# A change to a kernel

A Trainium2 kernel in Tile for eight cores. Each change is traced through the code before it is run; then its result is given, and at the end why.

## The inputs

From the reference program:

~~~python
kernel_name = 'mk_recurrent_d1_jaxref_r8_9c4b99'
~~~

The reference program's inputs, by name, type and shape, before any split over the cores:

~~~text
L0_attn_u: bfloat16 [2, 1024, 512]
L0_attn_Lambda_ri: bfloat16 [64, 2]
L0_attn_p_ri: bfloat16 [64, 2]
L0_attn_q_ri: bfloat16 [64, 2]
L0_attn_Vc_ri: bfloat16 [64, 64, 2]
L0_attn_Ct_ri: bfloat16 [1, 64, 2]
L0_attn_Bp: bfloat16 [64, 1]
L0_attn_D: bfloat16 [1]
L0_attn_log_step: bfloat16 [1]
L0_ffn_w1: bfloat16 [1376, 512]
L0_ffn_w3: bfloat16 [1376, 512]
L0_ffn_w2: bfloat16 [512, 1376]
L0_ffn_lora_A1: bfloat16 [16, 512]
L0_ffn_lora_B1: bfloat16 [1376, 16]
L0_ffn_lora_A3: bfloat16 [16, 512]
L0_ffn_lora_B3: bfloat16 [1376, 16]
L0_ffn_lora_A2: bfloat16 [16, 1376]
L0_ffn_lora_B2: bfloat16 [512, 16]
~~~

## The kernel

This version passes the check below.

~~~python
import math
import ml_dtypes
import numpy as np
import concourse.bass as bass
import concourse.tile as tile
from concourse import mybir
from concourse.libnrt import (
    PhysicalAddress,
    get_dma_mask_from_physical,
    logical_to_physical_core_id,
)
F32 = mybir.dt.float32
BF16 = mybir.dt.bfloat16
ALU = mybir.AluOpType
ACTF = mybir.ActivationFunctionType
AX = mybir.AxisListType
ENG = mybir.EngineType
DIM, HID, R, NST, L = 512, 1376, 16, 64, 512
U32 = mybir.dt.uint32
SEG = 172
NWARM = 9
GROUP = [list(range(8))]
def input_shard_spec():
    return {"L0_attn_u": ("core_a", ("core_b", "hbm"), None)}
def _tables():
    l = np.arange(L)
    al = np.pi * l / L
    c, sn = np.cos(al), np.sin(al)
    c[L // 2] = 0.0
    cs = np.stack([c, sn]).reshape(2, 2, L // 2).transpose(1, 0, 2)
    cs = np.repeat(cs.reshape(2, L), 64, axis=0).astype(np.float32)
    r = np.arange(128)[:, None, None]
    u = np.arange(4)[None, ::-1, None]
    k = np.arange(4)[None, None, :]
    w = np.exp(1j * np.pi * (128 * k + r) / L) * np.exp(1j * np.pi * k * u / 2)
    w = w * np.exp(2j * np.pi * r * u / L) / L
    wre = np.stack([w.real, -w.imag], axis=-1)
    wim = np.stack([w.imag, w.real], axis=-1)
    wz = np.concatenate([wre, wim], axis=1).reshape(128, 64)
    cr = np.cos(np.pi * (128 * np.arange(4)[None, :] + np.arange(128)[:, None]) / L)
    ph = 2 * np.pi * np.arange(128)[:, None] * np.arange(128)[None, ::-1] / 128
    two = np.zeros((128, 128))
    two[0:64] = np.tile(np.eye(64), (1, 2))
    tab = np.concatenate([cr, wz, two], axis=1).astype(np.float32)
    dft = np.concatenate([np.cos(ph), -np.sin(ph)], axis=1).astype(np.float32)
    return tuple(np.ascontiguousarray(a) for a in (tab, dft, cs))
def kernel(tc: tile.TileContext, ins: dict, outs: list) -> None:
    nc = tc.nc
    V, S, G, PE = nc.vector, nc.scalar, nc.gpsimd, nc.tensor
    x_d = ins["L0_attn_u"][0]
    out_d = outs[0].rearrange("b t d -> (b t) d")
    w1, w3, w2 = ins["L0_ffn_w1"], ins["L0_ffn_w3"], ins["L0_ffn_w2"]
    eye = np.eye(128)
    tab_n, dft_n, cs_n = _tables()
    tab_d = nc.inline_tensor(tab_n, name="tab_r")
    dft_d = nc.inline_tensor(dft_n, name="tab_dft")
    cs_d = nc.inline_tensor(cs_n, name="tab_cs")
    id_d = nc.inline_tensor(
        np.concatenate([eye, eye[::-1]], axis=1).astype(ml_dtypes.bfloat16), name="tab_id"
    )
    kpad = nc.dram_tensor("kpad", [1, 128 + L], BF16)
    with (
        tc.sbuf_pool(name="keep", bufs=1) as kp,
        tc.sbuf_pool(name="work", bufs=3) as wk,
        tc.psum_pool(name="ph", bufs=2) as ph,
        tc.psum_pool(name="po", bufs=1) as po,
        tc.psum_pool(name="pt", bufs=2) as pt,
    ):
        def dap(t, off, ap):
            v = t[tuple([slice(0, 1)] + [slice(None)] * (len(t.shape) - 1))]
            return bass.AP(tensor=v.tensor, offset=v.offset + off, ap=ap)
        x = kp.tile([128, 2, DIM], BF16, name="x")
        idj = kp.tile([128, 256], BF16, name="idj")
        ident = idj[:, 0:128]
        x1 = [kp.tile([128, 8, 256], BF16, name=f"x1_{t}") for t in range(2)]
        x1.append(kp.tile([128, 4, 256], BF16, name="x1_2"))
        x3 = [kp.tile([128, 8, 256], BF16, name=f"x3_{t}") for t in range(2)]
        x3.append(kp.tile([128, 4, 256], BF16, name="x3_2"))
        xr = kp.tile([128, 4, 256], BF16, name="xr")
        x2 = kp.tile([128, 17, 348], BF16, name="x2")
        aa = kp.tile([128, DIM], BF16, name="aa")
        bs = [kp.tile([32, 4, 2, 4, R], BF16, name=f"bs{i}") for i in range(2)]
        bl = [kp.tile([44, 8, R], BF16, name=f"bl{i}") for i in range(2)]
        bb = kp.tile([32, 5, 4, 2, 2, 32], BF16, name="bb")
        br = kp.tile([64, 8, 2, 2, 32], BF16, name="br")
        b2 = kp.tile([128, 4, R], BF16, name="b2")
        prm = kp.tile([NST, 4, 2], BF16, name="prm")
        vc = kp.tile([NST, NST, 2], BF16, name="vc")
        bp = kp.tile([NST, NST], BF16, name="bp")
        ls = kp.tile([NST, 1], BF16, name="ls")
        dsk = kp.tile([1, 1], BF16, name="dsk")
        tab = kp.tile([128, 196], F32, name="tab")
        dft = kp.tile([128, 256], F32, name="dft")
        cs = kp.tile([128, L], F32, name="cs")
        def ldw(eng, xt, w, t):
            for n in range(2):
                for a2 in range(2):
                    p = 64 * n + 32 * a2
                    if t < 2:
                        src = dap(w, (2 * t + n) * DIM + 256 * a2,
                                  [[4 * DIM, 32], [SEG * DIM, 8], [1, 256]])
                    else:
                        src = dap(w, (SEG * n + 128) * DIM + 256 * a2,
                                  [[DIM, 32], [2 * SEG * DIM, 4], [1, 256]])
                    eng.dma_start(out=xt[p : p + 32], in_=src)
        def late(i):
            G.dma_start(
                out=bl[i][:], in_=dap(ins[LB[i]], 128 * R, [[R, 44], [SEG * R, 8], [1, R]])
            )
        LB = ("L0_ffn_lora_B1", "L0_ffn_lora_B3")
        mh = kp.tile([128, 1], F32, name="mh")
        zer = kp.tile([128, 1], F32, name="zer")
        wz = kp.tile([128, 512], BF16, name="wz")
        zro = kp.tile([1, 128], BF16, name="zro")
        xn = kp.tile([128, 2, DIM], BF16, name="xn")
        xnT = [kp.tile([128, 4, 256], BF16, name=f"xnT{i}") for i in range(2)]
        xnS = kp.tile([128, 4, 256], BF16, name="xnS")
        low = kp.tile([128, 2, 256], BF16, name="low")
        lowt = kp.tile([128, 2, 256], F32, name="lowt")
        mk2 = kp.tile([128, 2], F32, name="mk2")
        aT = kp.tile([128, 4, 128], BF16, name="aT")
        bT = kp.tile([128, 6, 128], BF16, name="bT")
        gT = kp.tile([128, 6, 2, 256], BF16, name="gT")
        y1 = [kp.tile([128, 4, 4, 32, 2], BF16, name=f"y1_{t}") for t in range(5)]
        y3 = [kp.tile([128, 4, 4, 32, 2], BF16, name=f"y3_{t}") for t in range(5)]
        yr = kp.tile([128, 4, 4, 32, 2], BF16, name="yr")
        y2f = kp.tile([128, 2, 2, 17, 32, 2], BF16, name="y2f")
        y2b = kp.tile([128, 3, 17, 32], BF16, name="y2b")
        b2x = kp.tile([128, 4, 4, 32], BF16, name="b2x")
        b2T = kp.tile([128, DIM], BF16, name="b2T")
        s_sb = kp.tile([128, 2, L], BF16, name="s_sb")
        low2 = kp.tile([128, 256], BF16, name="low2")
        ops = [po.tile([128, DIM], F32, name=f"op{t}") for t in range(2)]
        order = tc.manual_schedule()
        order.__enter__()
        nc.sync.dma_start(out=x[:, 0, :], in_=x_d[0:128, :])
        S.dma_start(out=x[:, 1, :], in_=x_d[128:256, :])
        nc.sync.dma_start(out=idj[:], in_=id_d[:, :])
        V.memset(zer[:], 0.0)
        V.memset(wz[:], 0.0)
        V.memset(mh[:], -0.5)
        V.memset(mk2[:], 0.0)
        for i in range(2):
            for n in range(2):
                V.memset(mk2[64 * n + 32 * i : 64 * n + 32 * i + 32, i : i + 1], 2.0)
        V.memset(bb[:], 0.0)
        G.memset(aa[0:64], 0.0)
        SY = nc.sync
        ldw(SY, x1[0], w1, 0)
        ldw(SY, x3[0], w3, 0)
        for i, nm in enumerate(("L0_ffn_lora_A1", "L0_ffn_lora_A3")):
            SY.dma_start(out=aa[32 * i : 32 * i + R, :], in_=ins[nm][:, :])
        for i in range(2):
            SY.dma_start(
                out=bs[i][:].rearrange("j a n t r -> j (a n) (t r)"),
                in_=dap(ins[LB[i]], 0, [[4 * R, 32], [SEG * R, 8], [1, 4 * R]]),
            )
        ldw(SY, x1[1], w1, 1)
        ldw(SY, x3[1], w3, 1)
        SY.dma_start(out=tab[:], in_=tab_d[:, :])
        SY.dma_start(out=cs[:], in_=cs_d[:, :])
        def ldp(i, nm):
            G.dma_start(out=prm[:, i, :], in_=dap(ins["L0_attn_" + nm], 0, [[2, NST], [1, 2]]))
        ldp(0, "Lambda_ri")
        ldp(1, "p_ri")
        ldp(2, "Ct_ri")
        S.activation(out=zro[:], in_=wz[0:1, 0:128], func=ACTF.Silu)
        S.copy(out=xr[:].rearrange("p a d -> p (a d)")[:, 0:512], in_=wz[:])
        S.copy(out=xr[:].rearrange("p a d -> p (a d)")[:, 512:1024], in_=wz[:])
        S.copy(out=bT[:, 5], in_=wz[:, 0:128])
        S.copy(out=x2[:, 16, 0:348], in_=wz[:, 0:348])
        brf = br[:].rearrange("p a b c d -> p (a b c d)")
        for h in range(2):
            S.copy(out=brf[:, 512 * h : 512 * h + 512], in_=wz[0:64, :])
        S.copy(out=x2[:, 0:16, 344:348], in_=wz[:, 0:64].rearrange("p (a d) -> p a d", d=4))
        def ld2(a):
            SY.dma_start(
                out=x2[32 * a : 32 * a + 32, 0:16, 0:344],
                in_=w2[:, 344 * a : 344 * (a + 1)].rearrange("(b j) o -> j b o", j=32),
            )
        ld2(0)
        ldw(SY, x1[2], w1, 2)
        ld2(1)
        ldw(SY, x3[2], w3, 2)
        ld2(2)
        for a in range(4):
            SY.dma_start(
                out=x2[32 * a : 32 * a + R, 16, 0:344],
                in_=ins["L0_ffn_lora_A2"][:, 344 * a : 344 * (a + 1)],
            )
        ld2(3)
        SY.dma_start(out=dft[:], in_=dft_d[:, :])
        for i, w in enumerate((w1, w3)):
            for a2 in range(2):
                for n in range(2):
                    p = 64 * i + 32 * a2 + 16 * n
                    SY.dma_start(
                        out=xr[p : p + 12],
                        in_=dap(w, (SEG * n + 160) * DIM + 256 * a2,
                                [[DIM, 12], [2 * SEG * DIM, 4], [1, 256]]),
                    )
        def warm(k, n):
            for i in range(k):
                PE.matmul(ops[0][:, 0:n], lhsT=wz[:, 0:128], rhs=wz[:, 0:n], start=True, stop=True)
        warm(8, 512)
        mvs, rss, ves = [], [], []
        for t in range(2):
            mvs.append(wk.tile([128, 2], F32, name="mv"))
            rss.append(wk.tile([128, 1], F32, name="rs"))
            ves.append(wk.tile([128, 1], F32, name="ve"))
        def stats(t):
            st = wk.tile([128, 6], F32, name="st")
            V.bn_stats(out=st[:], in_=x[:, t, :])
            return st
        def rstd(t, st):
            V.bn_aggr(out=mvs[t][:], in_=st[:])
            V.tensor_scalar_add(out=ves[t][:], in0=mvs[t][:, 1:2], scalar1=1e-5)
            G.tensor_tensor(out=rss[t][:], in0=ves[t][:], in1=mh[:], op=ALU.pow)
        def norm(t):
            V.tensor_scalar(
                out=xn[:, t, :], in0=x[:, t, :], scalar1=mvs[t][:, 0:1], scalar2=rss[t][:],
                op0=ALU.subtract, op1=ALU.mult,
            )
        rstd(0, stats(0))
        G.dma_start(out=vc[:], in_=ins["L0_attn_Vc_ri"][:, :, :])
        st1 = stats(1)
        norm(0)
        rstd(1, st1)
        norm(1)
        def flip(y, xt):
            V.transpose(
                y[:].rearrange("p q a j e -> p q a (j e)").bitcast(U32),
                xt.bitcast(U32).rearrange("p a (i q) -> p q a i", q=4),
            )
        def fl(y, xs, u):
            flip(y[u], xs[u // 2][:, slice(u % 2, 8, 2) if u < 4 else slice(0, 4), :])
        G.dma_start(out=bp[:], in_=dap(ins["L0_attn_Bp"], 0, [[0, NST], [1, NST]]))
        ldp(3, "q_ri")
        G.dma_start(out=ls[:], in_=dap(ins["L0_attn_log_step"], 0, [[0, NST], [1, 1]]))
        G.dma_start(out=dsk[:], in_=dap(ins["L0_attn_D"], 0, [[1, 1], [1, 1]]))
        T2 = [slice(0, 128), slice(128, 256)]
        FT = slice(0, 256)
        tps = []
        for t in range(2):
            for h in range(2):
                pool, nm = (ph, "hp") if t and h else (pt, "tp")
                tp = pool.tile([128, 4, 128], BF16, name=nm)
                tps.append(tp)
                for k in range(4):
                    for n in range(2):
                        PE.transpose(
                            tp[64 * n : 64 * n + 64, k, :], xn[:, t, 4 * h + k : DIM : 8], ident
                        )
            for h in range(2):
                S.copy(out=xnT[h][:, :, T2[t]], in_=tps[2 * t + h][:])
        fl(y1, x1, 0)
        fl(y3, x3, 0)
        s4 = S4(nc, kp, pt, prm, vc, bp, ls, dsk, cs, tab, dft, kpad, idj[:, 128:256])
        s4.vb()
        S.copy(out=aa[64:128], in_=aa[0:64])
        fl(y1, x1, 1)
        fl(y3, x3, 1)
        s4.params()
        def mk_aT():
            ap = pt.tile([128, 4, 128], BF16, name="tp")
            for k in range(4):
                for n in range(2):
                    PE.transpose(ap[64 * n : 64 * n + 64, k, :], aa[:, 4 * n + k : DIM : 8], ident)
            S.copy(out=aT[:], in_=ap[:])
        def mk_bT():
            tp = pt.tile([128, 4, 128], BF16, name="tp")
            for g in range(4):
                for a in range(4):
                    PE.transpose(
                        tp[:, g, 32 * a : 32 * a + 32],
                        bb[:, g, a].rearrange("j n i r -> j (n i r)"), idj[0:32, 0:32],
                    )
            S.copy(out=bT[:, 0:4], in_=tp[:])
        def mk_bT2():
            tp = pt.tile([128, 128], BF16, name="tp")
            tr = pt.tile([128, 128], BF16, name="tp")
            for a in range(4):
                PE.transpose(
                    tp[:, 32 * a : 32 * a + 32],
                    bb[:, 4, a].rearrange("j n i r -> j (n i r)"), idj[0:32, 0:32],
                )
            for m in range(8):
                PE.transpose(
                    tr[:, 16 * m : 16 * m + 12],
                    br[32:44, m].rearrange("j n i r -> j (n i r)"), idj[32:44, 32:44],
                )
            S.copy(out=bT[:, 4], in_=tp[:])
            S.copy(
                out=bT[:, 5].rearrange("p (m j) -> p m j", j=16)[:, :, 0:12],
                in_=tr[:].rearrange("p (m j) -> p m j", j=16)[:, :, 0:12],
            )
        def mk_low():
            lps = [pt.tile([128, 256], F32, name="tp") for _ in range(2)]
            for k in range(4):
                for n in range(2):
                    q = slice(64 * n, 64 * n + 64)
                    PE.matmul(
                        lps[n][:], lhsT=aT[q, k, :], rhs=xnT[n][q, k, :], start=k == 0, stop=k == 3,
                        tile_position=(64 * n, 0),
                    )
            for i in range(2):
                S.mul(out=lowt[:, i], in_=lps[0][:], mul=mk2[:, i : i + 1])
            def fin():
                for i in range(2):
                    V.scalar_tensor_tensor(
                        out=low[:, i], in0=lps[1][:], scalar=mk2[:, i : i + 1], in1=lowt[:, i],
                        op0=ALU.mult, op1=ALU.add,
                    )
            return fin
        def main(hp, y, i, ts=FT, st=None):
            st = i == 0 if st is None else st
            for k in range(8):
                for n in range(2):
                    q = slice(64 * n, 64 * n + 64)
                    PE.matmul(
                        hp[:, n, i, ts], lhsT=y[q, k // 2, :, :, k % 2].rearrange("p a j -> p (a j)"),
                        rhs=xnT[k // 4][q, k % 4, ts], start=k == 0 and st, stop=False, tile_position=(64 * n, 0),
                        skip_group_check=True,
                    )
        def lora(hp, g, n, i, m, ts):
            p = slice(64 * n, 64 * n + 64)
            PE.matmul(
                hp[:, n, m, ts], lhsT=bT[p, 2 * (g % 2) + g // 2 if g < 4 else g, :], rhs=low[p, i, ts], start=False, stop=True,
                tile_position=(64 * n, 0), skip_group_check=True,
            )
        def acts(hp, u, ts, e):
            sg = wk.tile([128, 2, 256], BF16, name="sg")
            h3 = wk.tile([128, 2, 256], BF16, name="h3")
            if u < 5:
                S.activation(out=sg[:, :, ts], in_=hp[:, :, 0, ts], func=ACTF.Silu)
                S.copy(out=h3[:, :, ts], in_=hp[:, :, 1, ts])
                return lambda: e.tensor_tensor(
                    out=gT[:, u, :, ts], in0=h3[:, :, ts], in1=sg[:, :, ts], op=ALU.mult
                )
            S.activation(out=sg[:, 0, ts], in_=hp[:, 0, 0, ts], func=ACTF.Silu)
            return lambda: V.tensor_tensor(
                out=gT[:, 5, 0, ts], in0=hp[:, 1, 0, ts], in1=sg[:, 0, ts], op=ALU.mult
            )
        hps = {}
        def loras(u, ts=FT, e=V):
            hp = hps[u]
            if u < 5:
                for i in range(2):
                    for n in range(2):
                        lora(hp, u, n, i, i, ts)
            else:
                for n in range(2):
                    lora(hp, u, n, n, 0, ts)
            return acts(hp, u, ts, e)
        def new(u):
            hps[u] = ph.tile([128, 2, 2, 256], F32, name="hp")
        def xns(t):
            tp = pt.tile([128, 4, 128], BF16, name="tp")
            for k in range(4):
                PE.transpose(tp[:, k, :], xn[:, t, 128 * k : 128 * k + 128], ident)
            S.copy(out=xnS[:, :, t * 128 : (t + 1) * 128], in_=tp[:])
        xf = x2[:].bitcast(U32)
        def flip2(v, k):
            V.transpose(
                y2f[:, v, k].rearrange("p b j e -> p b (j e)").bitcast(U32),
                xf[:, :, 86 * v + k : 86 * v + k + 64 : 2],
            )
        new(0)
        main(hps[0], y1[0], 0, T2[0])
        main(hps[0], y3[0], 1, T2[0])
        main(hps[0], y1[0], 0, T2[1], False)
        main(hps[0], y3[0], 1, T2[1])
        mk_aT()
        for i in range(2):
            for n in range(2):
                S.copy(
                    out=bb[:, 0:4, :, n, i, 0:R],
                    in_=bs[i][:].rearrange("j a v (h n) r -> j n (v h) a r", n=2)[:, n],
                )
        mlow = mk_low()
        mk_bT()
        xf = x2[:].bitcast(U32)
        def flip2(v, k):
            V.transpose(
                y2f[:, v, k].rearrange("p b j e -> p b (j e)").bitcast(U32),
                xf[:, :, 86 * v + k : 86 * v + k + 64 : 2],
            )
        new(1)
        main(hps[1], y1[1], 0)
        s4.replicate()
        main(hps[1], y3[1], 1)
        fl(y1, x1, 2)
        fl(y1, x1, 3)
        fl(y3, x3, 2)
        fl(y3, x3, 3)
        mlow()
        s4.grid_a()
        m0 = loras(0)
        s4.square()
        m1 = loras(1, e=G)
        fl(y1, x1, 4)
        m0()
        s4.grid_b()
        fl(y3, x3, 4)
        s4.grid_c()
        G.dma_start(out=kpad[0:1, L : L + 128], in_=zro[:])
        for i in range(2):
            late(i)
        G.dma_start(out=b2[:], in_=ins["L0_ffn_lora_B2"].rearrange("(p k) r -> p k r", k=4))
        G.memset(b2x[:], 0.0)
        m1()
        for i in range(2):
            G.tensor_copy(
                out=bb[:, 4, :, :, i, 0:R], in_=bl[i][0:32].rearrange("j (a n) r -> j a n r", n=2)
            )
            G.tensor_copy(out=br[32:44, :, i, i, 0:R], in_=bl[i][32:44])
        G.tensor_scalar(
            out=b2x[:, :, :, 0:R], in0=b2[:].unsqueeze(2).broadcast_to([128, 4, 4, R]),
            scalar1=2.0, scalar2=None, op0=ALU.mult,
        )
        new(2)
        main(hps[2], y1[2], 0)
        xns(0)
        main(hps[2], y3[2], 1)
        m2 = loras(2, e=G)
        m2()
        new(3)
        main(hps[3], y1[3], 0)
        s4.kernel_a()
        main(hps[3], y3[3], 1)
        m3 = loras(3, e=G)
        xns(1)
        mk_bT2()
        new(4)
        main(hps[4], y1[4], 0)
        main(hps[4], y3[4], 1)
        m4 = loras(4)
        m3()
        flip2(0, 0)
        flip2(1, 0)
        s4.chain()
        flip2(0, 1)
        m4()
        flip2(1, 1)
        flip(yr, xr[:])
        new(5)
        s4.kernel_b()
        main(hps[5], yr, 0)
        m5 = loras(5)
        for n in range(2):
            V.transpose(y2b[:, n], x2[:, :, SEG * n + 128 : SEG * n + 160])
        rem = x2[:, :, 160:176]
        aps = [list(d) for d in rem.ap]
        m5()
        V.transpose(
            y2b[:, 2].rearrange("p b (n s) -> p b n s", n=2),
            bass.AP(tensor=rem.tensor, offset=rem.offset, ap=aps[:2] + [[SEG, 2]] + aps[2:]),
        )
        tp = pt.tile([128, 4, 128], BF16, name="tp")
        for k in range(4):
            PE.transpose(tp[:, k, :], b2x[:, k].rearrange("p c r -> p (c r)"), ident)
        S.copy(out=b2T[:].rearrange("p (f k) -> p k f", k=4), in_=tp[:])
        def w2c(g, n):
            if g < 4:
                return y2f[:, g % 2, g // 2, :, :, n]
            return y2b[:, n if g == 4 else 2]
        chunks = [(g, n) for g in range(5) for n in range(2)] + [(5, 0)]
        pieces = [(0, 0, 512), (1, 0, 256), (1, 256, 384), (1, 384, 512)]
        fin = [kp.tile([128, c1 - c0], BF16, name=f"fin{i}") for i, (t, c0, c1) in enumerate(pieces)]
        def conv(t):
            spt = pt.tile([128, L], F32, name="tp")
            for m in range(4):
                PE.matmul(
                    spt[:, 128 * m :], lhsT=xnS[:, m, T2[t]],
                    rhs=s4.hrev[:, L - 1 : 128 * m - 1 if m else None : -1],
                    start=m == 0, stop=m == 3, skip_group_check=True,
                )
            S.copy(out=s_sb[:, t, :], in_=spt[:])
        def down_low(t):
            l2 = pt.tile([128, 128], F32, name="tp")
            for i, (g, n) in enumerate(chunks):
                q = 32 * (i % 4)
                PE.matmul(
                    l2[q : q + 32, :], lhsT=w2c(g, n)[:, 16, :], rhs=gT[:, g, n, T2[t]],
                    start=i < 4, stop=i > 6, tile_position=(0, q),
                )
            V.tensor_copy(out=low2[:, T2[t]], in_=l2[:])
        def down(pc):
            t, c0, c1 = pieces[pc]
            op = ops[t][:, c0:c1]
            for i, (g, n) in enumerate(chunks):
                PE.matmul(
                    op, lhsT=gT[:, g, n, T2[t]], rhs=w2c(g, n)[:, c0 // 32 : c1 // 32, :],
                    start=i == 0, stop=False,
                )
            if c0 == 0 and t == 0:
                down_low(t)
                conv(t)
            PE.matmul(op, lhsT=low2[:, T2[t]], rhs=b2T[:, c0:c1], start=False, stop=True)
            sg2 = wk.tile([128, DIM], BF16, name="sg2")
            n = c1 - c0
            S.activation(out=sg2[:, 0:n], in_=op, func=ACTF.Silu)
            pr = wk.tile([128, DIM], BF16, name="pr")
            def tail():
                V.tensor_tensor(
                    out=pr[:, 0:n], in0=sg2[:, 0:n], in1=s_sb[:, t, c0:c1], op=ALU.mult
                )
                V.tensor_tensor(out=fin[pc][:], in0=pr[:, 0:n], in1=x[:, t, c0:c1], op=ALU.add)
            return tail
        down(0)()
        conv(1)
        down_low(1)
        for pc in range(1, len(pieces)):
            down(pc)()
        order.__exit__(None, None, None)
        res = [kp.tile([128, 8, c1 - c0], BF16, name=f"res{i}") for i, (t, c0, c1) in enumerate(pieces)]
        shared = [r[:] for r in res]
        with tc.collective(replica_groups=GROUP, shared_outs=shared, sems=len(pieces)) as cc:
            for arm in tc.SwitchCoreId([ENG.Pool, ENG.SP]):
                rank = arm.logical % 8
                base = arm.logical - rank
                phys = [
                    logical_to_physical_core_id(base + r, arm.node_id_4, trn_type="TRN2")
                    for r in range(8)
                ]
                masks = [get_dma_mask_from_physical(phys[r], phys[0]) for r in range(8)]
                if rank == 0:
                    cc.wait_entry_barrier(synchronizes=shared)
                    ov = out_d.rearrange("(r t p) d -> t p r d", t=2, p=128)
                    for i, (t, c0, c1) in enumerate(pieces):
                        nc.sync.dma_start(out=ov[t][:, 0, c0:c1], in_=fin[i][:])
                        n = sum(bin(masks[r]).count("1") for r in range(1, 8))
                        cc.wait_inc(cc.sems[i], n, acquire=[res[i][:]])
                        nc.sync.dma_start(out=ov[t][:, 1:8, c0:c1], in_=res[i][:, 1:8, :])
                else:
                    pa = PhysicalAddress.from_phys(phys[0], node_id=arm.node_id_4)
                    for i in range(len(pieces)):
                        cc.remote_dma(
                            res[i][:, rank, :], fin[i][:], remote_sem=cc.sems[i],
                            pid=pa.pnc, routing_id=pa.rid, dma_engine_mask=masks[rank],
                        )
class S4:
    def __init__(self, nc, kp, pt, prm, vc, bp, ls, dsk, cst, tab, dft, kpad, anti):
        self.__dict__.update(
            nc=nc, kp=kp, pt=pt, prm=prm, vc=vc, bp=bp, ls=ls, dsk=dsk, cst=cst, tab=tab,
            dft=dft, kpad=kpad, anti=anti,
        )
    def vb(self):
        nc, kp = self.nc, self.kp
        T = self.T = kp.tile([NST, 2, 2], F32, name="s4T")
        vb = kp.tile([NST, 2, NST], F32, name="vb")
        nc.gpsimd.tensor_tensor(
            out=vb[:], in0=self.vc[:].rearrange("p m c -> p c m"),
            in1=self.bp[:].unsqueeze(1).broadcast_to([NST, 2, NST]), op=ALU.mult,
        )
        self.red = lambda: nc.vector.reduce_sum(out=T[:, 0, :], in_=vb[:], axis=AX.X)
    def params(self):
        self.red()
        nc, kp = self.nc, self.kp
        V, G, S = nc.vector, nc.gpsimd, nc.scalar
        one = kp.tile([NST, 1], F32, name="c_e")
        G.memset(one[:], math.e)
        par = self.par = kp.tile([NST, 27], F32, name="par")
        nls = kp.tile([NST, 1], F32, name="nls")
        sig = par[:, 26:27]
        pf = kp.tile([NST, 4, 2], F32, name="pf")
        T = self.T
        Q = kp.tile([NST, 2, 2], F32, name="s4Q")
        G.tensor_copy(out=pf[:], in_=self.prm[:])
        G.tensor_copy(out=T[:, 1, :], in_=pf[:, 1, :])
        G.tensor_scalar(out=nls[:], in0=self.ls[:], scalar1=-1.0, scalar2=None, op0=ALU.mult)
        G.tensor_tensor(out=sig, in0=one[:], in1=nls[:], op=ALU.pow)
        G.tensor_scalar(out=sig, in0=sig, scalar1=2.0, scalar2=None, op0=ALU.mult)
        G.tensor_scalar(out=par[:, 24:25], in0=pf[:, 0, 0:1], scalar1=-1.0, scalar2=None, op0=ALU.mult)
        G.tensor_copy(out=par[:, 25:26], in_=pf[:, 0, 1:2])
        G.tensor_copy(out=Q[:, :, 0], in_=T[:, :, 1])
        G.tensor_scalar(out=Q[:, :, 1], in0=T[:, :, 0], scalar1=-1.0, scalar2=None, op0=ALU.mult)
        pv = par[:, 0:12].rearrange("p (j i c) -> p j i c", j=2, i=3)
        vf = pv[:, :, 0:2, :]
        ma = kp.tile([NST, 2, 2, 2], F32, name="ma")
        mb = kp.tile([NST, 2, 2, 2], F32, name="mb")
        for m, src, c in ((ma, T, 0), (mb, Q, 1)):
            G.tensor_tensor(
                out=m[:], in0=src[:].unsqueeze(1).broadcast_to([NST, 2, 2, 2]),
                in1=pf[:, 2:4, c : c + 1].unsqueeze(3).broadcast_to([NST, 2, 2, 2]), op=ALU.mult,
            )
        G.tensor_tensor(out=vf, in0=ma[:], in1=mb[:], op=ALU.add)
        def neg(o, i):
            G.tensor_scalar(out=o, in0=i, scalar1=-1.0, scalar2=None, op0=ALU.mult)
        neg(pv[:, 0, 2, 0:1], pv[:, 0, 1, 1:2])
        G.tensor_copy(out=pv[:, 0, 2, 1:2], in_=pv[:, 0, 1, 0:1])
        G.tensor_copy(out=pv[:, 1, 2, 0:1], in_=pv[:, 1, 0, 1:2])
        neg(pv[:, 1, 2, 1:2], pv[:, 1, 0, 0:1])
        vff = par[:, 0:12].rearrange("p (a c) -> p a c", c=2)
        vef = par[:, 12:24].rearrange("p (a c) -> p a c", c=2)
        G.tensor_copy(out=vef[:, :, 0], in_=vff[:, :, 1])
        neg(vef[:, :, 1], vff[:, :, 0])
        self.dz = kp.tile([1, 4], BF16, name="dz")
        G.memset(self.dz[:], 0.0)
        G.tensor_copy(out=self.dz[:, 3:4], in_=self.dsk[:])
    def replicate(self):
        nc, kp = self.nc, self.kp
        pps = self.pt.tile([128, 27], F32, name="tp")
        nc.tensor.matmul(
            pps[:], lhsT=self.tab[0:64, 68:196], rhs=self.par[:], start=True, stop=True
        )
        self.pr2 = kp.tile([128, 27], F32, name="pr2")
        nc.scalar.copy(out=self.pr2[:], in_=pps[:])
    def grid_a(self):
        nc, kp, pr2 = self.nc, self.kp, self.pr2
        V, G, S = nc.vector, nc.gpsimd, nc.scalar
        H = L // 2
        C, Sn = self.cst[:, 0:H], self.cst[:, H:L]
        fe = self.fe = kp.tile([128, 2, H], F32, name="fe")
        sq = kp.tile([128, 2, H], F32, name="sq")
        t1 = kp.tile([128, H], F32, name="t1")
        t2 = kp.tile([128, H], F32, name="t2")
        S.mul(out=t1[:], in_=C, mul=pr2[:, 25:26])
        S.mul(out=t2[:], in_=Sn, mul=pr2[:, 26:27])
        V.tensor_tensor(out=fe[:, 1], in0=t2[:], in1=t1[:], op=ALU.subtract)
        S.mul(out=fe[:, 0], in_=C, mul=pr2[:, 24:25])
        self.sq = sq
    def square(self):
        fe, sq, S = self.fe, self.sq, self.nc.scalar
        S.activation(out=sq[:], in_=fe[:], func=ACTF.Square)
    def grid_b(self):
        nc, kp, sq = self.nc, self.kp, self.sq
        d2 = self.d2 = kp.tile([128, L // 2], F32, name="d2")
        nc.vector.tensor_tensor(out=d2[:], in0=sq[:, 0], in1=sq[:, 1], op=ALU.add)
        nc.vector.reciprocal(out=d2[:], in_=d2[:])
    def grid_c(self):
        nc, kp = self.nc, self.kp
        H = L // 2
        ge = self.ge = kp.tile([128, 2, H], F32, name="ge")
        nc.vector.tensor_tensor(
            out=ge[:], in0=self.fe[:], in1=self.d2[:].unsqueeze(1).broadcast_to([128, 2, H]),
            op=ALU.mult,
        )
    def kernel_a(self):
        nc, kp, pt, tab = self.nc, self.kp, self.pt, self.tab
        V, G, PE, S = nc.vector, nc.gpsimd, nc.tensor, nc.scalar
        kk = self.kk = kp.tile([128, 4, 6, 2], F32, name="kk")
        for c in range(4):
            if c % 2 == 0:
                kkp = pt.tile([128, 2, 12], F32, name="tp")
            p = slice(64 * (c // 2), 64 * (c // 2) + 64)
            q = 128 * (c % 2)
            for j in range(2):
                PE.matmul(
                    kkp[:, c % 2, :], lhsT=self.ge[p, j, q : q + 128],
                    rhs=self.pr2[p, 12 * j : 12 * j + 12], start=j == 0, stop=j == 1,
                    tile_position=(64 * (c // 2), 0),
                )
            if c % 2:
                S.copy(out=kk[:, c - 1 : c + 1].rearrange("p a b c -> p a (b c)"), in_=kkp[:])
    def chain(self):
        nc, kp, tab, kk = self.nc, self.kp, self.tab, self.kk
        V = nc.vector
        cr = tab[:, 0:4]
        def tl(n, shape=(128, 4, 2)):
            return kp.tile(list(shape), F32, name=n)
        def bc(ap):
            return ap.unsqueeze(2).broadcast_to([128, 4, 2])
        den, dsq, rm = tl("den"), tl("dsq"), tl("rm", (128, 4))
        V.tensor_tensor(out=den[:], in0=kk[:, :, 4, :], in1=bc(cr), op=ALU.mult)
        m = tl("mm", (128, 4, 2, 2, 2))
        for i, k in enumerate((3, 5)):
            V.tensor_tensor(
                out=m[:, :, i], in0=kk[:, :, 1:3, :],
                in1=kk[:, :, k, :].unsqueeze(3).broadcast_to([128, 4, 2, 2]), op=ALU.mult,
            )
        V.tensor_scalar_add(out=den[:, :, 0], in0=den[:, :, 0], scalar1=1.0)
        p4 = tl("p4", (128, 4, 2, 2))
        V.tensor_tensor(out=p4[:], in0=m[:, :, :, 0, :], in1=m[:, :, :, 1, :], op=ALU.add)
        V.tensor_tensor(out=dsq[:], in0=den[:], in1=den[:], op=ALU.mult)
        nm = tl("nm", (128, 4, 2, 2))
        V.tensor_tensor(
            out=nm[:], in0=p4[:], in1=den[:].unsqueeze(3).broadcast_to([128, 4, 2, 2]), op=ALU.mult
        )
        V.tensor_tensor(out=rm[:], in0=dsq[:, :, 0], in1=dsq[:, :, 1], op=ALU.add)
        A = tl("at")
        V.tensor_tensor(out=A[:], in0=nm[:, :, 0], in1=nm[:, :, 1], op=ALU.add)
        V.reciprocal(out=rm[:], in_=rm[:])
        V.tensor_tensor(out=rm[:], in0=rm[:], in1=cr, op=ALU.mult)
        V.tensor_tensor(out=A[:], in0=A[:], in1=bc(rm[:]), op=ALU.mult)
        V.tensor_tensor(out=A[:], in0=kk[:, :, 0, :], in1=A[:], op=ALU.subtract)
        zp = tl("zp", (128, 8, 8))
        V.tensor_tensor(
            out=zp[:], in0=tab[:, 4:68].rearrange("p (a b) -> p a b", a=8),
            in1=A[:].rearrange("p a b -> p (a b)").unsqueeze(1).broadcast_to([128, 8, 8]),
            op=ALU.mult,
        )
        self.z = kp.tile([128, 8], F32, name="z")
        V.reduce_sum(out=self.z[:], in_=zp[:], axis=AX.X)
    def kernel_b(self):
        nc, kp, pt, tab = self.nc, self.kp, self.pt, self.tab
        V, PE, S = nc.vector, nc.tensor, nc.scalar
        z = self.z
        kps = pt.tile([128, 4], F32, name="tp")
        PE.matmul(kps[:], lhsT=self.dft[:, 0:128], rhs=z[:, 0:4], start=True, stop=False)
        PE.matmul(kps[:], lhsT=self.dft[:, 128:256], rhs=z[:, 4:8], start=False, stop=False)
        PE.matmul(kps[:], lhsT=self.anti[0:1, :], rhs=self.dz[:], start=False, stop=True)
        kbf = kp.tile([128, 4], BF16, name="kbf")
        S.copy(out=kbf[:], in_=kps[:])
        kpad = self.kpad
        nc.sync.dma_start(out=kpad[0, 0:L].rearrange("(p u) -> p u", u=4), in_=kbf[:])
        base = kpad[0:1, :]
        rd = bass.AP(tensor=base.tensor, offset=base.offset, ap=[[1, 128], [1, L]])
        self.hrev = kp.tile([128, L], BF16, name="hrev")
        nc.sync.dma_start(out=self.hrev[:], in_=rd)
~~~

## The check

Each version is built for the chip and then run in the instruction-level simulator with its race detector on. The run must end, and the outputs must be finite and agree with the reference within bounds. A version can fail by a data race, a semaphore race, a deadlock, NaN or inf, wrong values, a read of memory that it has not written, or a refusal by the build. The simulator fills memory that was never written with NaN and refuses most reads of bytes that still belong to an earlier tile. Tile gives a tile its slot at its first write; tiles of one tag take their slots in the order in which the code first writes them, while other ready work may be reordered; a deadlock over slots is found when the kernel is built.

## Change 1, to the kernel above

~~~diff
--- before.py
+++ after.py
@@ -115,11 +115,11 @@
         xn = kp.tile([128, 2, DIM], BF16, name="xn")
         xnT = [kp.tile([128, 4, 256], BF16, name=f"xnT{i}") for i in range(2)]
         xnS = kp.tile([128, 4, 256], BF16, name="xnS")
-        low = kp.tile([128, 2, 256], BF16, name="low")
-        lowt = kp.tile([128, 2, 256], F32, name="lowt")
+        low = kp.tile([128, 256], BF16, name="low")
+        lowt = kp.tile([128, 256], F32, name="lowt")
         mk2 = kp.tile([128, 2], F32, name="mk2")
         aT = kp.tile([128, 4, 128], BF16, name="aT")
-        bT = kp.tile([128, 6, 128], BF16, name="bT")
+        bT = kp.tile([128, 2, 6, 128], BF16, name="bT")
         gT = kp.tile([128, 6, 2, 256], BF16, name="gT")
         y1 = [kp.tile([128, 4, 4, 32, 2], BF16, name=f"y1_{t}") for t in range(5)]
         y3 = [kp.tile([128, 4, 4, 32, 2], BF16, name=f"y3_{t}") for t in range(5)]
@@ -130,7 +130,8 @@
         b2T = kp.tile([128, DIM], BF16, name="b2T")
         s_sb = kp.tile([128, 2, L], BF16, name="s_sb")
         low2 = kp.tile([128, 256], BF16, name="low2")
-        ops = [po.tile([128, DIM], F32, name=f"op{t}") for t in range(2)]
+        opp = po.tile([128, 2, 2, 256], F32, name="opp")
+        ops = [opp[:, t].rearrange("p a b -> p (a b)") for t in range(2)]
         order = tc.manual_schedule()
         order.__enter__()
         nc.sync.dma_start(out=x[:, 0, :], in_=x_d[0:128, :])
@@ -167,7 +168,7 @@
         S.activation(out=zro[:], in_=wz[0:1, 0:128], func=ACTF.Silu)
         S.copy(out=xr[:].rearrange("p a d -> p (a d)")[:, 0:512], in_=wz[:])
         S.copy(out=xr[:].rearrange("p a d -> p (a d)")[:, 512:1024], in_=wz[:])
-        S.copy(out=bT[:, 5], in_=wz[:, 0:128])
+        S.copy(out=bT[:, :, 5], in_=wz[:, 0:256].rearrange("p (i c) -> p i c", i=2))
         S.copy(out=x2[:, 16, 0:348], in_=wz[:, 0:348])
         brf = br[:].rearrange("p a b c d -> p (a b c d)")
         for h in range(2):
@@ -261,6 +262,12 @@
         fl(y1, x1, 1)
         fl(y3, x3, 1)
         s4.params()
+        for i in range(2):
+            for n in range(2):
+                V.tensor_copy(
+                    out=bb[:, 0:4, :, n, i, 0:R],
+                    in_=bs[i][:].rearrange("j a v (h n) r -> j n (v h) a r", n=2)[:, n],
+                )
         def mk_aT():
             ap = pt.tile([128, 4, 128], BF16, name="tp")
             for k in range(4):
@@ -275,7 +282,8 @@
                         tp[:, g, 32 * a : 32 * a + 32],
                         bb[:, g, a].rearrange("j n i r -> j (n i r)"), idj[0:32, 0:32],
                     )
-            S.copy(out=bT[:, 0:4], in_=tp[:])
+            for i in range(2):
+                S.mul(out=bT[:, i, 0:4], in_=tp[:], mul=mk2[:, i : i + 1])
         def mk_bT2():
             tp = pt.tile([128, 128], BF16, name="tp")
             tr = pt.tile([128, 128], BF16, name="tp")
@@ -289,11 +297,13 @@
                     tr[:, 16 * m : 16 * m + 12],
                     br[32:44, m].rearrange("j n i r -> j (n i r)"), idj[32:44, 32:44],
                 )
-            S.copy(out=bT[:, 4], in_=tp[:])
-            S.copy(
-                out=bT[:, 5].rearrange("p (m j) -> p m j", j=16)[:, :, 0:12],
-                in_=tr[:].rearrange("p (m j) -> p m j", j=16)[:, :, 0:12],
-            )
+            for i in range(2):
+                S.mul(out=bT[:, i, 4], in_=tp[:], mul=mk2[:, i : i + 1])
+                S.mul(
+                    out=bT[:, i, 5].rearrange("p (m j) -> p m j", j=16)[:, :, 0:12],
+                    in_=tr[:].rearrange("p (m j) -> p m j", j=16)[:, :, 0:12],
+                    mul=mk2[:, i : i + 1],
+                )
         def mk_low():
             lps = [pt.tile([128, 256], F32, name="tp") for _ in range(2)]
             for k in range(4):
@@ -303,15 +313,8 @@
                         lps[n][:], lhsT=aT[q, k, :], rhs=xnT[n][q, k, :], start=k == 0, stop=k == 3,
                         tile_position=(64 * n, 0),
                     )
-            for i in range(2):
-                S.mul(out=lowt[:, i], in_=lps[0][:], mul=mk2[:, i : i + 1])
-            def fin():
-                for i in range(2):
-                    V.scalar_tensor_tensor(
-                        out=low[:, i], in0=lps[1][:], scalar=mk2[:, i : i + 1], in1=lowt[:, i],
-                        op0=ALU.mult, op1=ALU.add,
-                    )
-            return fin
+            S.copy(out=lowt[:], in_=lps[0][:])
+            return lambda: V.tensor_tensor(out=low[:], in0=lps[1][:], in1=lowt[:], op=ALU.add)
         def main(hp, y, i, ts=FT, st=None):
             st = i == 0 if st is None else st
             for k in range(8):
@@ -325,7 +328,7 @@
         def lora(hp, g, n, i, m, ts):
             p = slice(64 * n, 64 * n + 64)
             PE.matmul(
-                hp[:, n, m, ts], lhsT=bT[p, 2 * (g % 2) + g // 2 if g < 4 else g, :], rhs=low[p, i, ts], start=False, stop=True,
+                hp[:, n, m, ts], lhsT=bT[p, i, 2 * (g % 2) + g // 2 if g < 4 else g, :], rhs=low[p, ts], start=False, stop=True,
                 tile_position=(64 * n, 0), skip_group_check=True,
             )
         def acts(hp, u, ts, e):
@@ -353,12 +356,29 @@
                     lora(hp, u, n, n, 0, ts)
             return acts(hp, u, ts, e)
         def new(u):
-            hps[u] = ph.tile([128, 2, 2, 256], F32, name="hp")
+            hps[u] = opp if u == 2 else ph.tile([128, 2, 2, 256], F32, name="hp")
         def xns(t):
             tp = pt.tile([128, 4, 128], BF16, name="tp")
             for k in range(4):
                 PE.transpose(tp[:, k, :], xn[:, t, 128 * k : 128 * k + 128], ident)
             S.copy(out=xnS[:, :, t * 128 : (t + 1) * 128], in_=tp[:])
+        xf = x2[:].bitcast(U32)
+        def flip2(v, k):
+            V.transpose(
+                y2f[:, v, k].rearrange("p b j e -> p b (j e)").bitcast(U32),
+                xf[:, :, 86 * v + k : 86 * v + k + 64 : 2],
+            )
+        new(0)
+        main(hps[0], y1[0], 0, T2[0])
+        main(hps[0], y3[0], 1, T2[0])
+        main(hps[0], y1[0], 0, T2[1], False)
+        main(hps[0], y3[0], 1, T2[1])
+        mk_aT()
+        mk_bT()
+        new(1)
+        main(hps[1], y1[1], 0)
+        mlow = mk_low()
+        main(hps[1], y3[1], 1)
         xf = x2[:].bitcast(U32)
         def flip2(v, k):
             V.transpose(
@@ -385,16 +405,14 @@
                 y2f[:, v, k].rearrange("p b j e -> p b (j e)").bitcast(U32),
                 xf[:, :, 86 * v + k : 86 * v + k + 64 : 2],
             )
-        new(1)
-        main(hps[1], y1[1], 0)
-        s4.replicate()
-        main(hps[1], y3[1], 1)
         fl(y1, x1, 2)
         fl(y1, x1, 3)
         fl(y3, x3, 2)
+        mlow()
         fl(y3, x3, 3)
-        mlow()
+        s4.replicate()
         s4.grid_a()
+        s4.grid_f()
         m0 = loras(0)
         s4.square()
         m1 = loras(1, e=G)
@@ -616,8 +634,8 @@
         t1 = kp.tile([128, H], F32, name="t1")
         t2 = kp.tile([128, H], F32, name="t2")
         S.mul(out=t1[:], in_=C, mul=pr2[:, 25:26])
-        S.mul(out=t2[:], in_=Sn, mul=pr2[:, 26:27])
-        V.tensor_tensor(out=fe[:, 1], in0=t2[:], in1=t1[:], op=ALU.subtract)
+        G.tensor_scalar(out=t2[:], in0=Sn, scalar1=pr2[:, 26:27], scalar2=None, op0=ALU.mult)
+        self.grid_f = lambda: V.tensor_tensor(out=fe[:, 1], in0=t2[:], in1=t1[:], op=ALU.subtract)
         S.mul(out=fe[:, 0], in_=C, mul=pr2[:, 24:25])
         self.sq = sq
     def square(self):
~~~

### Trace

1. Hunks in order.
 - `low` and `lowt` lose their `i` axis. `bT` gains one: [128, 2, 6, 128].
 - The two `op` tiles become one PSUM tile `opp` [128,2,2,256] F32, with `ops[t]` as views.
 - The zero fill of `bT` group 5 covers both `i`.
 - Four `V.tensor_copy` into `bb` follow `s4.params()`.
 - `mk_bT` and `mk_bT2` write `bT[:, i, ...]` scaled by `mk2`.
 - `mk_low` copies `lps[0]` and adds `lps[1]`, with no mask.
 - `lora` indexes `bT[p, i, ...]` and `low[p, ts]`.
 - `new(2)` uses `opp`.
 - A block is inserted: `new(0)`, four mains, `mk_aT`, `mk_bT`, `new(1)`, `mk_low`, mains.
 - The old `new(1)` and its mains go, `mlow` moves between flips, and `replicate` moves after it.
 - `t2` moves to GpSimd, and the subtract into `grid_f`.

2. Is the old block gone? The inserted hunk ends at old line 364 and new 384; the next starts at old 385 and new 405. Both leave 20 lines untouched: the second `flip2` body, `new(0)`, the four mains, `mk_aT()`, the `S.copy` loop on `bb`, `mlow = mk_low()`, `mk_bT()`, and another `flip2` head. So group 0, `mk_aT`, `mk_low` and `mk_bT` all run twice. The finding so far is duplication, whose slots and values must be traced.

3. Slots of tag `hp` (bufs=2, 2 banks each). First writes run: tps[3], hp0a, hp1, hp0b, hp3, hp4, hp5.
 - tps[3] has one slot and is freed by the `S.copy` into `xnT[1]`; hp0a takes the other.
 - hp1 takes the slot of tps[3].
 - hp0b needs hp0a's slot. hp0a has only PE writes as accessors, because `hps[0]` is rebound before `loras(0)`. Its release depends on PE mains issued earlier, so hp0b starts.
 - hp3 waits for `acts` of group 0 or 1, issued on ScalarE before.
 No cycle arises, and a tile that is written and never read leaves only its own writes to wait for.

4. Slots of tag `tp` (bufs=2). The order after the xnT tiles is ap, tp(bT), lps0a, lps1a, ap', lps0b, lps1b, tp'(bT), pps.
 - lps0a is freed by `S.copy(out=lowt[:], ...)`.
 - lps1a's reader is the first lambda, which is replaced before `mlow()` is called, so only PE writes hold it.
 - ap' and lps0b follow after `S.copy` of aT.
 - tp' takes lps0b's slot once `lowt` is copied; lps1b stays held until `mlow()`.
 - pps is written by `s4.replicate()`, now after `mlow()`, and tp' is freed by the two `S.mul`.
 VectorE reaches `mlow()` after flips that need only DMA-loaded weights. Question: can VectorE stall on PE while PE stalls on VectorE? `mlow()` needs lps1b, whose matmuls precede every wait for pps. Closed.

5. Values under repetition. The second `mk_aT` rewrites the same aT from unchanged `aa`. The `S.copy` of `bb` rewrites what `V.tensor_copy` stored, from the same `bs`. The second `mk_bT` writes the same bT. Write-after-read on `bb` (PE transposes, then `S.copy`) is between tiles whose accesses Tile tracks. `bb` was zeroed by `V.memset(bb[:], 0.0)` earlier on VectorE. The copy's operands are [32,4,4,16] on each side, SBUF to SBUF on partitions 0–31. Same bytes result.

6. Accumulation bits in hp0b. The first main with `st=True` issues `start` at k==0 on `hp[:, n, 0, 0:128]`. The Trainium skill page on PSUM states that the first matmul's flag clears bits of the whole 2 KiB bank in the written quadrants, so stale hp0a bits go. The mains for i=1 and the second half, without start, overwrite and then accumulate. The output spans 128 partitions, hence all quadrants. Index n is one bank: 2×256×4 = 2048 bytes. Two row tiles n=0 and n=1 land in different banks.

7. `opp`: bank n=0 holds ops[0], bank n=1 holds ops[1]. Bank total is 4 (hp) + 2 (opp) + 2 (tp) = 8, which fits. `warm` writes ops[0]. Group 2's k==0 start then clears both banks. `acts` for u=2 reads `hp[:, :, 0, ts]` and `[:, :, 1, ts]` on ScalarE; its multiply reads only SBUF `sg` and `h3`. `down(0)` later starts on ops[0], the same tile, so Tile orders it after those reads. `ops[t][:, c0:c1]` slices an AP; p, (a b) is contiguous, 512 wide.

8. LoRA algebra. Before: bT row · (mk2[:, i]·(lps0+lps1)). Now: (mk2[:, i]·bT) · (lps0+lps1). Rows of bT are (n i r), row 64n+32i+r, and mk2[:, i] is 2.0 exactly on 64n+32i..+31. So for n=1, i=0 rows 64–95 survive in both. Doubling is exact in bf16. Could unmasked `low` rows be NaN times zero? `aa[0:64]` is memset and copied to 64–127, so those rows are finite. The PSUM input limit holds: `in0=lps[1]` is PSUM, `in1=lowt` SBUF.

9. bT coverage. Groups 0–3: both `S.mul` in `mk_bT` before `loras(0)`. Group 4: `mk_bT2`, from a fully written `tp`. Group 5: columns 16m+12..15 come from `S.copy(out=bT[:, :, 5], ...)` with zeros of `wz[:, 0:256]` as [128,2,128]; columns 0:12 come from `tr`, read only there. For u=5, `lora(hp, u, n, n, 0, ts)` picks i=n, matching the diagonal `br[32:44, :, i, i, 0:R]`. `mk2` is F32 [128,1] as scale, written long before.

10. S4. `replicate` writes pr2 before `grid_a`. The GpSimd `tensor_scalar` reads `cst` and pr2 and writes `t2`, all SBUF, so the page rule that GpSimd cannot touch PSUM is not met. `grid_f` is bound in `grid_a`, called next, and writes `fe[:, 1]` after t1 and t2. `square()` reads all of `fe` after that. `kernel_a` still finds pr2 written.

11. Growth in SBUF is 1536 bytes for bT less 1536 saved on low and lowt, so there is no space question.

12. Weighing: the duplicated block costs time but leaves the same values, and its orphaned tiles release through PE or ScalarE work already issued. The riskiest new access is the second `new(0)` tile reusing hp0a's slot, closed by `start=k == 0 and st` clearing the bank. Next is `opp` shared between group 2 and `down`, closed by being one tile under dependency tracking. The forecast is that the version passes.

Verdict before the run: it passes the check (chance of passing: 86 in 100).

### Result

The version passed the check.

## Why change 1 passed

A near version read memory that it had not written, or went out of bounds:

~~~text
concourse.bass_interp.WorkerFailure: Worker process crashed during simulation: 1 (exit code 1), 2 (exit code 1), 3 (exit code 1), 4 (exit code 1), 5 (exit code 1), 6 (exit code 1), 7 (exit code 1), 8 (exit code 1)
Worker 1 raised RuntimeError: Attempt to read data for sbuf tensor low_143 (id: 40) accessed memory that's uninitialized
(The other workers' errors are in this exception's `raised`, and on stderr.)
~~~

From that version to this one:

~~~diff
--- before.py
+++ after.py
@@ -406,9 +406,4 @@
                 xf[:, :, 86 * v + k : 86 * v + k + 64 : 2],
             )
-        s4.replicate()
-        s4.grid_a()
-        m0 = loras(0)
-        s4.square()
-        m1 = loras(1, e=G)
         fl(y1, x1, 2)
         fl(y1, x1, 3)
@@ -416,5 +411,10 @@
         mlow()
         fl(y3, x3, 3)
+        s4.replicate()
+        s4.grid_a()
         s4.grid_f()
+        m0 = loras(0)
+        s4.square()
+        m1 = loras(1, e=G)
         fl(y1, x1, 4)
         m0()
~~~

The place most easily broken is the order around `low`. `low` is now written only by the lambda that `mk_low` returns, `V.tensor_tensor(out=low[:], in0=lps[1][:], in1=lowt[:], op=ALU.add)`, so nothing fills it until `mlow()` is called. `lora` reads it as `rhs=low[p, ts]`. Here `mlow()` stands before `m0 = loras(0)` and `m1 = loras(1, e=G)`, so the write is recorded first and the matmuls depend on it.

The near version issued `s4.replicate()`, `s4.grid_a()`, both `loras` calls and `s4.square()` ahead of `mlow()`. The LoRA matmuls then read an unwritten tile, and the simulator refused with `low_143` "accessed memory that's uninitialized". The deciding rule comes from the check and that message: bytes that such a matmul reads must be written before the first read.

That order also put `s4.square()`, which reads all of `fe`, ahead of `s4.grid_f()`, the only writer of `fe[:, 1]`. That second fault is not reported by the message; this version calls `s4.grid_f()` first.

The duplicated block is harmless: `mlow` is rebound, the first lambda is never called, and the surviving one reads `lowt` and `lps[1]` of the second pair of `lps` tiles. The repeated `new(0)` tile starts on cleared written-bits, because `start=k == 0 and st` clears the bits of each bank (not the data) and the first matmuls then overwrite.

The trace in hindsight. Steps 3 to 6 decided most of it: the two `hp` and two `tp` slots free without a cycle, and the second group 0 starts on cleared bits. Step 10 closed the `fe[:, 1]` order. The order of the write of `low` before `loras(0)`, where the near version failed, was listed in step 1 and used for slots in step 4, but never closed as a first-write question. The pass settles the doubts about the duplicated block, the shared `opp` and the GpSimd `t2` under the simulator only; no run on a chip is shown.

To carry over. When the only writer of a tile, or of a part of it such as `fe[:, 1]`, is a closure such as `mlow` or `s4.grid_f`, find where the closure is called and check that every reader of that tile or part is issued after it.
